# A change to a kernel

A Trainium2 kernel in raw Bass. Each change is traced through the code before it is run; then its result is given, and at the end why.

## The inputs

The reference program's inputs, by name, type and shape:

~~~text
dense_ctx: float32 [512, 16]
ids: int32 [512, 64]
tbl_0: float32 [12500, 16]
tbl_1: float32 [1000, 16]
tbl_2: float32 [1000, 16]
tbl_3: float32 [125000, 16]
tbl_4: float32 [12500, 16]
tbl_5: float32 [1250, 16]
tbl_6: float32 [12500, 16]
tbl_7: float32 [125000, 16]
tbl_8: float32 [1000, 16]
tbl_9: float32 [1250, 16]
tbl_10: float32 [125000, 16]
tbl_11: float32 [12500, 16]
tbl_12: float32 [1250, 16]
tbl_13: float32 [125000, 16]
tbl_14: float32 [1250, 16]
tbl_15: float32 [1000, 16]
tbl_16: float32 [1250, 16]
tbl_17: float32 [1250, 16]
tbl_18: float32 [12500, 16]
tbl_19: float32 [1000, 16]
tbl_20: float32 [12500, 16]
tbl_21: float32 [12500, 16]
tbl_22: float32 [12500, 16]
tbl_23: float32 [125000, 16]
tbl_24: float32 [1250, 16]
tbl_25: float32 [12500, 16]
tbl_26: float32 [125000, 16]
tbl_27: float32 [1000, 16]
tbl_28: float32 [1250, 16]
tbl_29: float32 [1000, 16]
tbl_30: float32 [125000, 16]
tbl_31: float32 [1250, 16]
tbl_32: float32 [125000, 16]
tbl_33: float32 [12500, 16]
tbl_34: float32 [125000, 16]
tbl_35: float32 [1000, 16]
tbl_36: float32 [1250, 16]
tbl_37: float32 [1000, 16]
tbl_38: float32 [12500, 16]
tbl_39: float32 [12500, 16]
tbl_40: float32 [1250, 16]
tbl_41: float32 [125000, 16]
tbl_42: float32 [125000, 16]
tbl_43: float32 [12500, 16]
tbl_44: float32 [1250, 16]
tbl_45: float32 [1000, 16]
tbl_46: float32 [12500, 16]
tbl_47: float32 [125000, 16]
tbl_48: float32 [12500, 16]
tbl_49: float32 [1000, 16]
tbl_50: float32 [125000, 16]
tbl_51: float32 [12500, 16]
tbl_52: float32 [12500, 16]
tbl_53: float32 [1000, 16]
tbl_54: float32 [12500, 16]
tbl_55: float32 [1250, 16]
tbl_56: float32 [1000, 16]
tbl_57: float32 [1000, 16]
tbl_58: float32 [1000, 16]
tbl_59: float32 [1250, 16]
tbl_60: float32 [12500, 16]
tbl_61: float32 [1250, 16]
tbl_62: float32 [1250, 16]
tbl_63: float32 [1000, 16]
W_top1: float32 [400, 512]
b_top1: float32 [512]
W_top2: float32 [512, 256]
b_top2: float32 [256]
W_top3: float32 [256, 1]
L0_rec_W0: float32 [4096, 128]
L0_rec_W1: float32 [8192, 128]
L0_rec_W2: float32 [8192, 128]
~~~

## The kernel

This version passes the check below.

~~~python
from contextlib import ExitStack
import numpy as np
import concourse.bass as bass
from concourse import mybir
ALU = mybir.AluOpType
ACT = mybir.ActivationFunctionType
AX = mybir.AxisListType
F32 = mybir.dt.float32
F32R = mybir.dt.float32r
I32 = mybir.dt.int32
P = 128
B = 512
F = 64
D = 16
N = 128
COLS = 512
SAMPLES = COLS // D
GROUPS = B // SAMPLES
TILES = COLS // P
TS = P // D
BLOCK = 4
BLOCKS = GROUPS // BLOCK
H1, H2 = 512, 256
QUAD = 4
QUADS = F // QUAD
SLOTS = TILES * QUADS
YBANKS = 4
ROTA = 5
ROTB = 4
TILES0 = [(kb, a) for kb in range(ROTB) for a in range(ROTA if kb == 0 else ROTA - 1)]
NT0 = len(TILES0)
ZBUFS = 3
ZHBUFS = 2
SPLIT = range(1, NT0, 2)
NSPLIT = len(SPLIT)
MIXED = [8]
DVE_QUADS = [q for q in range(QUADS) if q % 2 == 0]
ACT_QUADS = [q for q in range(QUADS) if q % 2 == 1 or q in MIXED]
POOL_QUADS = [q for q in range(QUADS) if q % 2 == 1][1:]
ND, NA, ADDS = len(DVE_QUADS), len(ACT_QUADS), len(POOL_QUADS)
TMPS = 3
FOLD_AFTER = {DVE_QUADS[1]: 0, DVE_QUADS[3]: 1, DVE_QUADS[4]: 2}
HIGH_SLOT = 5
LOW_SLOT = 10
XS3_SLOT = 4
XT_SLOT = 8
X_OUT_SLOT = 9
L0_SLOT = [18 + (n * 40) // (NT0 - 1) for n in range(NT0)]
Z_SLOT = [s - 8 for s in L0_SLOT]
ZHI_SLOT = [s - 6 for s in L0_SLOT]
ZLO_SLOT = [s - 4 for s in L0_SLOT]
COPY_SLOT = {2: 0, 3: 1, 4: 2}
HIGH0_SLOT = 59
LOW0_SLOT = 60
SUM_SLOT = 12
G_SLOT = 12
G_OUT_SLOT = 13
H_SLOT = 18
H_OUT_SLOT = 19
GX_USES = 2 + TILES
LEAD = 1
GX_END = GROUPS * GX_USES + BLOCKS - 2 + LEAD
def quads_before(quads, slot):
    return slot // QUADS * len(quads) + sum(q < slot % QUADS for q in quads)
AHEAD_D = LEAD - quads_before(DVE_QUADS, 1 - YBANKS)
AHEAD_A = LEAD - quads_before(ACT_QUADS, 1 - YBANKS)
def halves_done(k, quads):
    return k * (2 * TILES * ND) + 2 * (quads + AHEAD_D)
def act_done(k, quads):
    return k * (TILES * NA) + (quads + AHEAD_A)
def adds_done(k, adds):
    return k * (TILES * ADDS) + (adds + LEAD)
def folds_done(k, folds):
    return k * (3 * TILES) + (folds + LEAD)
def gx_count(k, block, uses):
    return k * GX_USES + block + (uses + LEAD)
def tmp_slot(t, a):
    return (t * (NA - 1) + a - 1) % TMPS
def in_loops(eng, group, phase):
    with eng.Fori(0, BLOCKS - 1, 1) as block:
        with eng.Fori(0, BLOCK, 1) as q:
            group(eng.snap(block * BLOCK + q), q, block, True)
        phase(block)
    last = BLOCKS - 1
    with eng.Fori(0, BLOCK - 1, 1) as q:
        group(eng.snap(q + last * BLOCK), q, last, True)
    group(GROUPS - 1, BLOCK - 1, last, False)
def dlrm(nc, tables, ids, id_base, mask, eye, w0a, w0b, w1, w2, dense, wt1, bt1, wt2, bt2, wt3, y):
    x_dram = nc.dram_tensor("x_scratch", (GROUPS, F, COLS), F32, kind="Internal").ap()
    with ExitStack() as ctx:
        def sb(name, shape, dt=F32):
            return ctx.enter_context(nc.sbuf_tensor(name, shape, dt))
        def psum(name, shape):
            return ctx.enter_context(nc.psum_tensor(name, shape, F32))
        def sem(name):
            return ctx.enter_context(nc.semaphore(name))
        h0sum = sb("h0sum", [P, B])
        h1sum = sb("h1sum", [P, SAMPLES + B])
        h2sum = sb("h2sum", [P, TS + B])
        ident = sb("ident", [P, P])
        rota = sb("rota", [P, ROTA, COLS])
        rotb = sb("rotb", [P, ROTB, COLS])
        w1_hi = sb("w1_hi", [P, F * N], F32R)
        w1_lo = sb("w1_lo", [P, F * N], F32R)
        w2_sb = sb("w2_sb", [P, F, N])
        w0 = sb("w0", [P, NT0 - NSPLIT, N])
        w0_hi = sb("w0_hi", [P, NSPLIT, N], F32R)
        w0_lo = sb("w0_lo", [P, NSPLIT, N], F32R)
        gbuf = sb("gbuf", [P, F, P + TS])
        base_sb = sb("base_sb", [P, D], I32)
        idx = sb("idx", [P, (GROUPS + 1) * D], I32)
        idx_now = sb("idx_now", [P, D], I32)
        raw = sb("raw", [P, D * D])
        xnext = sb("xnext", [P, TILES, F])
        xs = sb("xs", [P, TILES, F])
        mask_sb = sb("mask_sb", [P, TS])
        bd = sb("bd", [P, TS, F])
        z = sb("z", [P, ZBUFS, COLS])
        z_hi = sb("z_hi", [P, ZHBUFS, COLS], F32R)
        z_lo = sb("z_lo", [P, ZHBUFS, COLS], F32R)
        h0_hi = sb("h0_hi", [P, COLS], F32R)
        h0_lo = sb("h0_lo", [P, COLS], F32R)
        tmp = sb("tmp", [P, TMPS, QUAD * N])
        acc_d = sb("acc_d", [P, 2, QUAD * N])
        acc_p = sb("acc_p", [P, 2, QUAD * N])
        h1 = sb("h1", [P, TILES, N])
        yq = psum("yq", [P, YBANKS, QUAD * N])
        l0acc = psum("l0acc", [P, COLS])
        gx = psum("gx", [P, COLS])
        ids_in = sem("ids_in")
        idx_ready = sem("idx_ready")
        consts_in = sem("consts_in")
        w0_in = sem("w0_in")
        w0_summed = sem("w0_summed")
        w0_hi_ready = sem("w0_hi_ready")
        w0_ready = sem("w0_ready")
        w1_in = [sem("w1_in0"), sem("w1_in1")]
        w1_hi_ready = sem("w1_hi_ready")
        w1_lo_ready = sem("w1_lo_ready")
        w2_in = sem("w2_in")
        looked_up = sem("looked_up")
        idx_staged = sem("idx_staged")
        x_written = sem("x_written")
        xt_in = sem("xt_in")
        rotb_in = [sem(f"rotb_in{kb}") for kb in range(ROTB)]
        rota_in = [None] + [sem(f"rota_in{a}") for a in range(1, ROTA)]
        z_ready = sem("z_ready")
        z_used = sem("z_used")
        z_hi_ready = sem("z_hi_ready")
        z_lo_ready = sem("z_lo_ready")
        h0_hi_ready = sem("h0_hi_ready")
        h0_lo_ready = sem("h0_lo_ready")
        h0_summed = sem("h0_summed")
        xs_ready = sem("xs_ready")
        bd_ready = sem("bd_ready")
        y_ready = sem("y_ready")
        dve_half = sem("dve_half")
        act_quad = sem("act_quad")
        pool_add = sem("pool_add")
        fold = sem("fold")
        gx_ready = sem("gx_ready")
        gx_taken = sem("gx_taken")
        zeroed = sem("zeroed")
        first_x_out = sem("first_x_out")
        bd_zeroed = sem("bd_zeroed")
        weights_in = sem("weights_in")
        dense_turned = sem("dense_turned")
        dense_ready = sem("dense_ready")
        lin1 = sem("lin1")
        hid1_ready = sem("hid1_ready")
        lin2 = sem("lin2")
        hid2_ready = sem("hid2_ready")
        lin3 = sem("lin3")
        y_in_sbuf = sem("y_in_sbuf")
        y_out = sem("y_out")
        a_flat, b_flat = rota[:].rearrange("p a c -> p (a c)"), rotb[:].rearrange("p a c -> p (a c)")
        small = H1 + B + B // P * D
        wt1_sb = a_flat[:, 0:3 * H1].rearrange("p (k f) -> p k f", f=H1)
        wt2_sb = a_flat[:, 3 * H1:3 * H1 + H1 // P * H2].rearrange("p (k f) -> p k f", f=H2)
        wt1d_sb = b_flat[0:D, 0:H1]
        dense_t = b_flat[0:D, H1:H1 + B]
        dense_sb = b_flat[:, H1 + B:small].rearrange("p (b d) -> p b d", d=D)
        bt1_sb = b_flat[:, small:small + H1 // P]
        bt2_sb = b_flat[:, small + H1 // P:small + (H1 + H2) // P]
        wt3_sb = b_flat[:, small + (H1 + H2) // P:small + (H1 + 2 * H2) // P]
        hid1 = [acc_d[:, 0, :], acc_d[:, 1, :], acc_p[:, 0, :], acc_p[:, 1, :]]
        hid2 = [z[:, 0, :], z[:, 1, :]]
        y_sb = z[0:1, 2, :]
        lin2_bank = [gx, l0acc]
        w1_view = w1.rearrange("(i j) n -> j i n", j=P)
        w2_view = w2.rearrange("(i j) n -> j i n", j=P)
        start = gbuf[:].rearrange("p i b -> p (i b)")
        w0a_sb = start[:, 0:NT0 * N].rearrange("p (t n) -> p t n", n=N)
        w0b_sb = start[:, NT0 * N:2 * NT0 * N].rearrange("p (t n) -> p t n", n=N)
        ids_sb = start[:, 2 * NT0 * N:2 * NT0 * N + GROUPS * D].bitcast(I32)
        CH = F // 4
        stage = [w2_sb[:, 0:CH, :], w2_sb[:, CH:2 * CH, :]]
        block = ctx.enter_context(nc.Block())
        @block.sync
        def _(sp):
            for r in range(TILES):
                rows = slice(r * SAMPLES, (r + 1) * SAMPLES)
                sp.dma_start(ids_sb[rows, :].rearrange("s (g f) -> s g f", f=D),
                             ids[:, r * D:(r + 1) * D].rearrange("(g s) f -> s g f", s=SAMPLES)).then_inc(ids_in, 16)
            sp.dma_start(base_sb[:], id_base).then_inc(ids_in, 16)
            sp.dma_start(ident[:], eye).then_inc(consts_in, 16)
            sp.dma_start(mask_sb[:], mask).then_inc(consts_in, 16)
            sp.dma_start(w0a_sb, w0a).then_inc(w0_in, 16)
            sp.dma_start(w0b_sb, w0b).then_inc(w0_in, 16)
            for c in range(2):
                sp.dma_start(stage[c], w1_view[:, c * CH:(c + 1) * CH, :]).then_inc(w1_in[c], 16)
            def bring(g, z_done):
                sp.wait_ge(looked_up, g * (16 * D) + 16 * D)
                dst = x_dram[bass.ds(g, 1), :, :].rearrange("o (r f) (s d) -> (o r) s f d", f=D, d=D)
                for r in range(TILES):
                    sp.dma_start(dst[r], raw[r * SAMPLES:(r + 1) * SAMPLES, :].rearrange("s (f d) -> s f d", d=D)).then_inc(x_written, 16)
                sp.wait_ge(x_written, g * (16 * TILES) + 16 * TILES)
                if z_done is not None:
                    sp.wait_ge(z_ready, z_done)
                for h in range(2):
                    sp.dma_start(rota[h * F:(h + 1) * F, 0, :], x_dram[bass.ds(g, 1), :, :].rearrange("o f c -> (o f) c")).then_inc(xt_in, 16)
                sp.wait_ge(xt_in, g * 32 + 32)
                for kb in range(ROTB):
                    for h in range(2):
                        first = F - 2 * kb - (1 - h)
                        sp.dma_start(rotb[h * F:(h + 1) * F, kb, :], rota[first:first + F, 0, :]).then_inc(rotb_in[kb], 16)
                    for a in range(1, ROTA) if kb == 0 else ():
                        for h in range(2):
                            sp.dma_start(rota[h * F:(h + 1) * F, a, :], rota[8 * a:8 * a + F, 0, :]).then_inc(rota_in[a], 16)
            bring(0, None)
            bring(1, NT0 + LEAD)
            sp.wait_ge(w1_lo_ready, F // CH)
            sp.dma_start(w2_sb[:], w2_view).then_inc(w2_in, 16)
            with sp.Fori(1, GROUPS - 1, 1) as k:
                bring(k + 1, k * NT0 + (NT0 + LEAD))
            sp.wait_ge(z_ready, GROUPS * NT0 + LEAD)
            sp.dma_start(dense_sb, dense.rearrange("(b p) d -> p b d", p=P)).then_inc(weights_in, 16)
            sp.dma_start(wt1_sb, wt1[0:3 * P, :].rearrange("(k p) f -> p k f", p=P)).then_inc(weights_in, 16)
            sp.dma_start(wt1d_sb, wt1[3 * P:3 * P + D, :]).then_inc(weights_in, 16)
            sp.dma_start(wt2_sb, wt2.rearrange("(k p) f -> p k f", p=P)).then_inc(weights_in, 16)
            with nc.allow_non_contiguous_dma(reason="a few hundred words"):
                sp.dma_start(bt1_sb, bt1.rearrange("(k p) -> p k", p=P)).then_inc(weights_in, 16)
                sp.dma_start(bt2_sb, bt2.rearrange("(k p) -> p k", p=P)).then_inc(weights_in, 16)
                sp.dma_start(wt3_sb, wt3.rearrange("(k p) o -> p (k o)", p=P)).then_inc(weights_in, 16)
            sp.wait_ge(y_in_sbuf, 1)
            sp.dma_start(y.rearrange("b o -> o b"), y_sb).then_inc(y_out, 16)
            sp.wait_ge(y_out, 16)
        def lookups(first, last):
            for f in range(first, last):
                nc.gpsimd.indirect_dma_start(out=raw[:, f * D:(f + 1) * D], out_offset=None, in_=tables,
                                             in_offset=bass.IndirectOffsetOnAxis(ap=idx_now[:, f:f + 1], axis=0)).then_inc(looked_up, 16)
        @block.gpsimd
        def _(pool):
            def stage_idx(g):
                nc.gpsimd.tensor_copy(idx_now[:], idx[:, bass.ds(g * D, D)]).then_inc(idx_staged, 1)
                pool.wait_ge(idx_staged, g + 1)
            for s in (pool_add, bd_ready):
                nc.gpsimd.sem_inc(s, LEAD)
            nc.gpsimd.memset(idx[:, GROUPS * D:], 0)
            pool.wait_ge(ids_in, 16 * (TILES + 1))
            nc.gpsimd.tensor_tensor(idx[:, 0:GROUPS * D].rearrange("p (g f) -> p g f", f=D), ids_sb.rearrange("p (g f) -> p g f", f=D),
                                    base_sb[:].unsqueeze(1).to_broadcast([P, GROUPS, D]), ALU.add).then_inc(idx_ready, 1)
            pool.wait_ge(idx_ready, 1)
            stage_idx(0)
            lookups(0, D)
            nc.gpsimd.memset(bd[:], 0.0).then_inc(bd_zeroed, 1)
            pool.wait_ge(x_written, 16 * TILES)
            stage_idx(1)
            lookups(0, D)
            pool.wait_ge(bd_zeroed, 1)
            pool.wait_ge(zeroed, 3)
            pool.wait_ge(consts_in, 32)
            def group(k, q, block_, layer0):
                given = 0
                for t in range(TILES):
                    if layer0 and t == 0:
                        pool.wait_ge(x_written, k * (16 * TILES) + 2 * 16 * TILES)
                        stage_idx(k + 2)
                    for a, quad in enumerate(POOL_QUADS, 1):
                        scaled = ACT_QUADS.index(quad)
                        pool.wait_ge(act_quad, act_done(k, t * NA + scaled + 1))
                        if a > 1:
                            pool.wait_ge(pool_add, adds_done(k, t * ADDS + a - 1))
                        acc = acc_p[:, t % 2, :]
                        nc.gpsimd.tensor_tensor(acc, acc, tmp[:, tmp_slot(t, scaled), :], ALU.add).then_inc(pool_add, 1)
                        if a == ADDS:
                            pool.wait_ge(xs_ready, k * TILES + (t + 1 + LEAD))
                            pool.wait_ge(gx_ready, gx_count(k, block_, ([2, 4, 5, 6] if layer0 else [1, 3, 4, 5])[t]))
                            nc.gpsimd.tensor_tensor(bd[:], xs[:, t:t + 1, :].to_broadcast([P, TS, F]),
                                                    mask_sb[:].unsqueeze(2).to_broadcast([P, TS, F]), ALU.mult).then_inc(bd_ready, 1)
                        upto = min(D, -(-(t * ADDS + a) * D // ((TILES - 1) * ADDS)))
                        if layer0 and upto > given:
                            lookups(given, upto)
                            given = upto
            in_loops(pool, group, lambda block_: None)
            pool.wait_ge(looked_up, (GROUPS + 1) * 16 * D)
        @block.scalar
        def _(act):
            def copy(out, in_, done):
                nc.scalar.activation(out, in_, ACT.Copy).then_inc(done, 1)
            def high(g, part):
                cols = slice(0, 3 * P) if part == 0 else slice(3 * P, COLS)
                copy(h0_hi[:, cols], l0acc[:, cols], h0_hi_ready)
            def z_high(g, n):
                act.wait_ge(z_ready, g * NT0 + (n + 1 + LEAD))
                if not (isinstance(g, int) and g == 0 and n // 2 < ZHBUFS):
                    act.wait_ge(z_used, g * NT0 + max(0, n - 2 * ZHBUFS + 1))
                copy(z_hi[:, n // 2 % ZHBUFS, :], z[:, n % ZBUFS, :], z_hi_ready)
            def x_out(g, uses):
                act.wait_ge(gx_ready, uses)
                act.wait_ge(xs_ready, g * TILES + LEAD)
                copy(xnext[:], gx[:].rearrange("p (t h i) -> p t h i", h=2, i=F)[:, :, 0, :], gx_taken)
            for s in (gx_taken, h0_hi_ready, z_hi_ready):
                nc.scalar.sem_inc(s, LEAD)
            nc.scalar.sem_inc(act_quad, AHEAD_A)
            act.wait_ge(w0_summed, 4)
            copy(w0_hi[:], w0a_sb[:, 1:NT0:2, :], w0_hi_ready)
            for c in range(2):
                act.wait_ge(w1_in[c], 16)
                copy(w1_hi[:, c * CH * N:(c + 1) * CH * N], stage[c].rearrange("p i n -> p (i n)"), w1_hi_ready)
            for c in range(2, F // CH):
                act.wait_ge(w1_lo_ready, c - 1)
                act.dma_start(stage[c % 2], w1_view[:, c * CH:(c + 1) * CH, :]).then_inc(w1_in[c % 2], 16)
            for c in range(2, F // CH):
                act.wait_ge(w1_in[c % 2], 32)
                copy(w1_hi[:, c * CH * N:(c + 1) * CH * N], stage[c % 2].rearrange("p i n -> p (i n)"), w1_hi_ready)
            act.wait_ge(gx_ready, 1)
            copy(xnext[:], gx[:].rearrange("p (t h i) -> p t h i", h=2, i=F)[:, :, 0, :], first_x_out)
            for n in SPLIT:
                z_high(0, n)
            act.wait_ge(z_used, NT0)
            high(0, 0)
            def group(k, q, block_, layer0):
                uses = 0
                for s in range(SLOTS):
                    t, qd = s // QUADS, s % QUADS
                    if qd in ACT_QUADS:
                        a = ACT_QUADS.index(qd)
                        if a == 0:
                            act.wait_ge(xs_ready, k * TILES + (t + 1 + LEAD))
                            act.wait_ge(fold, folds_done(k, max(0, 3 * (t - 1) + 1)))
                            out = acc_p[:, t % 2, :]
                        else:
                            before = t * (NA - 1) + a - 1 - TMPS
                            if before < 0:
                                act.wait_ge(pool_add, adds_done(k, 0))
                                act.wait_ge(dve_half, halves_done(k, LEAD - AHEAD_D))
                            else:
                                tile, quad = before // (NA - 1), ACT_QUADS[before % (NA - 1) + 1]
                                if quad in MIXED:
                                    act.wait_ge(dve_half, halves_done(k, tile * ND + DVE_QUADS.index(quad) + 1))
                                else:
                                    act.wait_ge(pool_add, adds_done(k, tile * ADDS + POOL_QUADS.index(quad) + 1))
                            out = tmp[:, tmp_slot(t, a), :]
                        act.wait_ge(y_ready, k * SLOTS + (s + 1))
                        for m in range(QUAD):
                            i = qd * QUAD + m
                            ins = nc.scalar.activation(out[:, m * N:(m + 1) * N], yq[:, s % YBANKS, m * N:(m + 1) * N],
                                                       ACT.Copy, scale=xs[:, t, i:i + 1])
                        ins.then_inc(act_quad, 1)
                    if s == HIGH_SLOT:
                        act.wait_ge(h0_lo_ready, k * 2 + (1 + LEAD))
                        high(k, 1)
                    if layer0 and s == X_OUT_SLOT:
                        x_out(k + 1, gx_count(k, block_, 1))
                        uses += 1
                    if qd == G_OUT_SLOT:
                        uses += 1
                        act.wait_ge(gx_ready, gx_count(k, block_, uses))
                        copy(gbuf[:, :, bass.ds(q * (TILES * TS) + t * TS, TS)].rearrange("p i s -> p s i"),
                             gx[:].rearrange("p (s i) -> p s i", i=F), gx_taken)
                    if s == H_OUT_SLOT:
                        uses += 1
                        act.wait_ge(gx_ready, gx_count(k, block_, uses))
                        copy(h1sum[:, bass.ds(k * SAMPLES, SAMPLES)], gx[:, 0:SAMPLES], gx_taken)
                    for n in SPLIT if layer0 else ():
                        if s == ZHI_SLOT[n]:
                            z_high(k + 1, n)
                    if layer0 and s == HIGH0_SLOT:
                        act.wait_ge(z_used, k * NT0 + 2 * NT0)
                        act.wait_ge(y_ready, k * SLOTS + 3 * QUADS)
                        high(k + 1, 0)
            def phase(block_):
                act.wait_ge(gx_ready, gx_count(block_ * BLOCK + BLOCK, block_, 1))
                copy(h2sum[:, bass.ds(block_ * P, P)], gx[:, 0:P], gx_taken)
            in_loops(act, group, phase)
            act.wait_ge(dense_turned, 1)
            copy(dense_t, l0acc[0:D, :], dense_ready)
            act.wait_ge(gx_ready, GX_END + 1)
            copy(gbuf[:, :, P:].rearrange("p i s -> p s i"), gx[:].rearrange("p (s i) -> p s i", i=F), gx_taken)
            act.wait_ge(gx_ready, GX_END + 2)
            copy(h1sum[:, B:B + SAMPLES], gx[:, 0:SAMPLES], gx_taken)
            act.wait_ge(gx_ready, GX_END + 3)
            copy(h2sum[:, B - P:], gx[:, 0:P + TS], gx_taken)
            act.wait_ge(weights_in, 16 * 7)
            for m in range(H1 // P):
                act.wait_ge(lin1, m + 1)
                nc.scalar.activation(hid1[m], yq[:, m, :], ACT.Relu, bias=bt1_sb[:, m:m + 1]).then_inc(hid1_ready, 1)
            for m in range(H2 // P):
                act.wait_ge(lin2, m + 1)
                nc.scalar.activation(hid2[m], lin2_bank[m][:], ACT.Relu, bias=bt2_sb[:, m:m + 1]).then_inc(hid2_ready, 1)
        @block.vector
        def _(dve):
            def product(g, n):
                kb, a = TILES0[n]
                if a == 0:
                    dve.wait_ge(rotb_in[kb], g * 32 + 32)
                elif kb == 0:
                    dve.wait_ge(rota_in[a], g * 32 + 32)
                if not (isinstance(g, int) and g == 0 and n < ZBUFS):
                    dve.wait_ge(z_used, g * NT0 + max(0, n - ZBUFS + 1))
                nc.vector.tensor_tensor(z[:, n % ZBUFS, :], rotb[:, kb, :], rota[:, a, :], ALU.mult).then_inc(z_ready, 1)
            def z_low(g, n):
                dve.wait_ge(z_hi_ready, g * NSPLIT + (n // 2 + 1 + LEAD))
                half = n // 2 % ZHBUFS
                nc.vector.tensor_tensor(z_lo[:, half, :], z[:, n % ZBUFS, :], z_hi[:, half, :].bitcast(F32), ALU.subtract).then_inc(z_lo_ready, 1)
            def low(g, part):
                cols = slice(0, 3 * P) if part == 0 else slice(3 * P, COLS)
                dve.wait_ge(h0_hi_ready, g * 2 + (part + 1 + LEAD))
                nc.vector.tensor_tensor(h0_lo[:, cols], l0acc[:, cols], h0_hi[:, cols].bitcast(F32),
                                        ALU.subtract).then_inc(h0_lo_ready, 1)
            def sum_depths(g):
                nc.vector.tensor_reduce(h0sum[:, bass.ds(g * SAMPLES, SAMPLES)], l0acc[:].rearrange("p (s d) -> p s d", d=D),
                                        AX.X, ALU.add).then_inc(h0_summed, 1)
            def scalars(t):
                nc.vector.tensor_copy(xs[:, t, :], xnext[:, t, :]).then_inc(xs_ready, 1)
            for s in (h0_lo_ready, h0_summed, xs_ready, fold, z_ready, z_lo_ready):
                nc.vector.sem_inc(s, LEAD)
            nc.vector.memset(h1[:], 0.0).then_inc(zeroed, 1)
            nc.vector.memset(acc_d[:], 0.0).then_inc(zeroed, 1)
            nc.vector.memset(acc_p[:], 0.0).then_inc(zeroed, 1)
            dve.wait_ge(zeroed, 3)
            nc.vector.sem_inc(dve_half, 2 * AHEAD_D)
            dve.wait_ge(w0_in, 32)
            nc.vector.tensor_tensor(w0a_sb[0:F, 0, :], w0a_sb[0:F, 0, :], w0b_sb[0:F, 0, :], ALU.add).then_inc(w0_summed, 1)
            nc.vector.tensor_tensor(w0a_sb[F:P, NT0 - 1, :], w0a_sb[F:P, NT0 - 1, :], w0b_sb[F:P, NT0 - 1, :], ALU.add).then_inc(w0_summed, 1)
            nc.vector.tensor_tensor(w0a_sb[:, 1:ROTA - 1, :], w0a_sb[:, 1:ROTA - 1, :], w0b_sb[:, 1:ROTA - 1, :], ALU.add).then_inc(w0_summed, 1)
            nc.vector.tensor_tensor(w0a_sb[:, ROTA:NT0 - 1, :], w0a_sb[:, ROTA:NT0 - 1, :], w0b_sb[:, ROTA:NT0 - 1, :],
                                    ALU.add).then_inc(w0_summed, 1)
            dve.wait_ge(w0_summed, 4)
            nc.vector.tensor_copy(w0[:], w0a_sb[:, 0:NT0:2, :]).then_inc(w0_ready, 1)
            dve.wait_ge(w0_hi_ready, 1)
            nc.vector.tensor_tensor(w0_lo[:], w0a_sb[:, 1:NT0:2, :], w0_hi[:].bitcast(F32), ALU.subtract).then_inc(w0_ready, 1)
            def w1_low(c):
                cols = slice(c * CH * N, (c + 1) * CH * N)
                dve.wait_ge(w1_hi_ready, c + 1)
                nc.vector.tensor_tensor(w1_lo[:, cols], stage[c % 2].rearrange("p i n -> p (i n)"), w1_hi[:, cols].bitcast(F32),
                                        ALU.subtract).then_inc(w1_lo_ready, 1)
            for c in range(F // CH):
                w1_low(c)
            for n in range(NT0):
                product(0, n)
                if n - 1 in SPLIT:
                    z_low(0, n - 1)
            dve.wait_ge(first_x_out, 1)
            for t in range(TILES - 1):
                scalars(t)
            low(0, 0)
            def fold_step(k, t, step):
                par, acc, slot = (t + 1) % 2, acc_d[:, (t + 1) % 2, :], (t - 1) % TILES
                if step == 0:
                    dve.wait_ge(pool_add, adds_done(k, t * ADDS))
                    dve.wait_ge(dve_half, halves_done(k, t * ND))
                    nc.vector.tensor_tensor(acc, acc, acc_p[:, par, :], ALU.add).then_inc(fold, 1)
                elif step == 1:
                    dve.wait_ge(fold, folds_done(k, 3 * t + 1))
                    nc.vector.tensor_tensor(acc[:, 0:2 * N], acc[:, 0:2 * N], acc[:, 2 * N:4 * N], ALU.add).then_inc(fold, 1)
                else:
                    dve.wait_ge(fold, folds_done(k, 3 * t + 2))
                    nc.vector.tensor_tensor(h1[:, slot, :], acc[:, 0:N], acc[:, N:2 * N], ALU.add).then_inc(fold, 1)
            def group(k, q_, block_, layer0):
                for s in range(SLOTS):
                    t, q = s // QUADS, s % QUADS
                    if q - 1 in MIXED:
                        j = DVE_QUADS.index(q - 1)
                        dve.wait_ge(act_quad, act_done(k, t * NA + ACT_QUADS.index(q - 1) + 1))
                        dve.wait_ge(dve_half, halves_done(k, t * ND + j))
                        acc = acc_d[:, t % 2, :]
                        nc.vector.tensor_tensor(acc, acc, tmp[:, tmp_slot(t, ACT_QUADS.index(q - 1)), :], ALU.add).then_inc(dve_half, 2)
                    if q in DVE_QUADS and q not in MIXED:
                        j = DVE_QUADS.index(q)
                        dve.wait_ge(y_ready, k * SLOTS + (s + 1))
                        if j == 0:
                            dve.wait_ge(xs_ready, k * TILES + (t + 1 + LEAD))
                            dve.wait_ge(fold, folds_done(k, 3 * t))
                        for m in range(QUAD):
                            i = q * QUAD + m
                            part, out = yq[:, s % YBANKS, m * N:(m + 1) * N], acc_d[:, t % 2, m * N:(m + 1) * N]
                            if j == 0:
                                ins = nc.vector.tensor_scalar(out, part, xs[:, t, i:i + 1], None, ALU.mult)
                            else:
                                if m % 2 == 0:
                                    dve.wait_ge(dve_half, halves_done(k, t * ND + j - 1) + (m // 2 + 1))
                                ins = nc.vector.scalar_tensor_tensor(out=out, in0=part, scalar=xs[:, t, i:i + 1], in1=out,
                                                                     op0=ALU.mult, op1=ALU.add)
                            if m % 2 == 1:
                                ins.then_inc(dve_half, 1)
                    if s == XS3_SLOT:
                        dve.wait_ge(act_quad, act_done(k, 0))
                        dve.wait_ge(dve_half, halves_done(k, 0))
                        dve.wait_ge(bd_ready, k * TILES + LEAD)
                        scalars(TILES - 1)
                    if s == LOW_SLOT:
                        low(k, 1)
                    if s == SUM_SLOT:
                        sum_depths(k)
                    if q in FOLD_AFTER:
                        if FOLD_AFTER[q] == 2:
                            dve.wait_ge(gx_ready, gx_count(k, block_, 0) if t == 0 else gx_count(k, block_, (3 if layer0 else 2) + t - 1))
                        fold_step(k, t, FOLD_AFTER[q])
                    if layer0:
                        for n in range(NT0):
                            if s == Z_SLOT[n]:
                                product(k + 1, n)
                            if s == ZLO_SLOT[n] and n in SPLIT:
                                z_low(k + 1, n)
                        if t == TILES - 1 and q in COPY_SLOT:
                            c = COPY_SLOT[q]
                            dve.wait_ge(act_quad, act_done(k, (c + 1) * NA))
                            dve.wait_ge(dve_half, halves_done(k, (c + 1) * ND))
                            dve.wait_ge(bd_ready, k * TILES + (c + 1 + LEAD))
                            dve.wait_ge(gx_taken, gx_count(k, block_, 1))
                            scalars(c)
                        if s == LOW0_SLOT:
                            low(k + 1, 0)
            in_loops(dve, group, lambda block_: None)
            dve.wait_ge(gx_ready, GX_END)
            for step in range(3):
                fold_step(GROUPS, 0, step)
            dve.wait_ge(lin3, 1)
            nc.vector.tensor_copy(y_sb, yq[0:1, 0, :]).then_inc(y_in_sbuf, 1)
        @block.tensor
        def _(pe):
            def turn(g, taken):
                pe.wait_ge(xt_in, g * 32 + 32)
                if taken is not None:
                    pe.wait_ge(gx_taken, taken)
                for t in range(TILES):
                    ins = nc.tensor.transpose(gx[:, t * P:(t + 1) * P], rota[:, 0, t * P:(t + 1) * P], ident[:])
                ins.then_inc(gx_ready, 1)
            def contract0(g, n):
                if n == 0 and not (isinstance(g, int) and g == 0):
                    pe.wait_ge(h0_lo_ready, g * 2 + LEAD)
                    pe.wait_ge(h0_summed, g + LEAD)
                if n in SPLIT:
                    pe.wait_ge(z_lo_ready, g * NSPLIT + (n // 2 + 1 + LEAD))
                    hi = z_hi[:, n // 2 % ZHBUFS, :]
                    nc.tensor.matmul(l0acc[:], w0_hi[:, n // 2, :], hi, start=False, stop=False)
                    nc.tensor.matmul(l0acc[:], w0_lo[:, n // 2, :], hi, start=False, stop=False)
                    nc.tensor.matmul(l0acc[:], w0_hi[:, n // 2, :], z_lo[:, n // 2 % ZHBUFS, :], start=False, stop=False).then_inc(z_used, 1)
                else:
                    pe.wait_ge(z_ready, g * NT0 + (n + 1 + LEAD))
                    nc.tensor.matmul(l0acc[:], w0[:, n // 2, :], z[:, n % ZBUFS, :],
                                     start=(n == 0), stop=(n == NT0 - 1)).then_inc(z_used, 1)
            def g_product(t):
                nc.tensor.matmul(gx[:], h1[:, (t - 1) % TILES, :], bd[:].rearrange("p s i -> p (s i)"),
                                 start=True, stop=True).then_inc(gx_ready, 1)
            def sum_h1():
                for t in range(TILES):
                    ins = nc.tensor.matmul(gx[:, t * TS:(t + 1) * TS], h1[:, t, :], mask_sb[:], start=True, stop=True)
                ins.then_inc(gx_ready, 1)
            pe.wait_ge(consts_in, 32)
            turn(0, None)
            pe.wait_ge(w0_ready, 2)
            for n in range(NT0):
                contract0(0, n)
            pe.wait_ge(w1_lo_ready, F // CH)
            pe.wait_ge(zeroed, 3)
            pe.wait_ge(first_x_out, 1)
            pe.wait_ge(bd_zeroed, 1)
            def group(k, q_, block_, layer0):
                uses = 0
                for s in range(SLOTS):
                    t, q = s // QUADS, s % QUADS
                    if q == 0:
                        pe.wait_ge(h0_lo_ready, k * 2 + (LEAD + (1 if t < TILES - 1 else 2)))
                    before = s - YBANKS
                    if before % QUADS in DVE_QUADS and before % QUADS not in MIXED:
                        pe.wait_ge(dve_half, halves_done(k, quads_before(DVE_QUADS, before + 1)))
                    else:
                        pe.wait_ge(act_quad, act_done(k, quads_before(ACT_QUADS, before + 1)))
                    lhs = slice(t * P, (t + 1) * P)
                    rhs = slice(q * QUAD * N, (q + 1) * QUAD * N)
                    bank = yq[:, s % YBANKS, :]
                    nc.tensor.matmul(bank, h0_hi[:, lhs], w1_hi[:, rhs], start=True, stop=False)
                    nc.tensor.matmul(bank, h0_hi[:, lhs], w1_lo[:, rhs], start=False, stop=False)
                    nc.tensor.matmul(bank, h0_lo[:, lhs], w1_hi[:, rhs], start=False, stop=True).then_inc(y_ready, 1)
                    if layer0:
                        if s == XT_SLOT:
                            turn(k + 1, gx_count(k, block_, uses))
                            uses += 1
                        for n in range(NT0):
                            if s == L0_SLOT[n]:
                                contract0(k + 1, n)
                    if q == G_SLOT:
                        pe.wait_ge(gx_taken, gx_count(k, block_, uses))
                        pe.wait_ge(fold, folds_done(k, 3 * t + 3))
                        pe.wait_ge(bd_ready, k * TILES + (t + LEAD))
                        g_product(t)
                        uses += 1
                    if s == H_SLOT:
                        pe.wait_ge(gx_taken, gx_count(k, block_, uses))
                        sum_h1()
                        uses += 1
            def phase(block_):
                pe.wait_ge(w2_in, 16)
                pe.wait_ge(gx_taken, gx_count(block_ * BLOCK + BLOCK, block_, 0))
                layer2(P)
            def layer2(samples):
                for i in range(F):
                    ins = nc.tensor.matmul(gx[:, 0:samples], w2_sb[:, i, :], gbuf[:, i, 0:samples], start=(i == 0), stop=(i == F - 1))
                ins.then_inc(gx_ready, 1)
            in_loops(pe, group, phase)
            def lin1_term(ms, weight, features, last=False):
                for m in ms:
                    ins = nc.tensor.matmul(yq[:, m, :], weight[:, m * P:(m + 1) * P], features, start=weight is first_weight, stop=last)
                    if last:
                        ins.then_inc(lin1, 1)
            first_weight = wt1_sb[:, 0, :]
            all_m = range(H1 // P)
            pe.wait_ge(weights_in, 16 * 7)
            pe.wait_ge(h0_lo_ready, GROUPS * 2 + LEAD)
            pe.wait_ge(h0_summed, GROUPS + LEAD)
            for c in range(B // P):
                ins = nc.tensor.transpose(l0acc[0:D, c * P:(c + 1) * P], dense_sb[:, c, :], ident[:])
            ins.then_inc(dense_turned, 1)
            pe.wait_ge(dve_half, halves_done(GROUPS, 0))
            pe.wait_ge(act_quad, act_done(GROUPS, 0))
            lin1_term(all_m, first_weight, h0sum[:])
            pe.wait_ge(gx_taken, GX_END)
            pe.wait_ge(fold, folds_done(GROUPS, 3))
            pe.wait_ge(bd_ready, GROUPS * TILES + LEAD)
            g_product(0)
            pe.wait_ge(dense_ready, 1)
            lin1_term(all_m[:2], wt1d_sb, dense_t)
            pe.wait_ge(gx_taken, GX_END + 1)
            sum_h1()
            lin1_term(all_m[2:], wt1d_sb, dense_t)
            pe.wait_ge(gx_taken, GX_END + 2)
            layer2(P + TS)
            lin1_term(all_m, wt1_sb[:, 1, :], h1sum[:, SAMPLES:])
            pe.wait_ge(gx_taken, GX_END + 3)
            lin1_term(all_m, wt1_sb[:, 2, :], h2sum[:, TS:], last=True)
            for m in range(H2 // P):
                for n in all_m:
                    pe.wait_ge(hid1_ready, n + 1)
                    ins = nc.tensor.matmul(lin2_bank[m][:], wt2_sb[:, n, m * P:(m + 1) * P], hid1[n], start=(n == 0), stop=(n == all_m[-1]))
                ins.then_inc(lin2, 1)
            for m in range(H2 // P):
                pe.wait_ge(hid2_ready, m + 1)
                ins = nc.tensor.matmul(yq[0:1, 0, :], wt3_sb[:, m:m + 1], hid2[m], start=(m == 0), stop=(m == H2 // P - 1))
            ins.then_inc(lin3, 1)
def kernel(**inputs):
    import concourse.bacc as _bacc
    from concourse.bass_utils import run_bass_kernel_spmd as _run
    a = {name: np.ascontiguousarray(x) for name, x in inputs.items()}
    tables = np.concatenate([a[f"tbl_{f}"] for f in range(F)], axis=0)
    starts = np.cumsum([0] + [a[f"tbl_{f}"].shape[0] for f in range(F - 1)]).astype(np.int32)
    id_base = np.repeat(starts.reshape(TILES, D), SAMPLES, axis=0)
    part = np.arange(P)
    shift = np.stack([2 * kb + (part < F) for kb in range(ROTB)], 1)
    first = np.stack([(part + 8 * r) % F for _, r in TILES0], 1)
    second = np.stack([(part - shift[:, kb]) % F for kb, _ in TILES0], 1)
    w0 = a["L0_rec_W0"]
    mask = (part[:, None] // D == np.arange(TS)).astype(np.float32)
    arrays = {
        "tables": tables, "ids": a["ids"], "id_base": id_base, "mask": mask, "eye": np.eye(P, dtype=np.float32),
        "w0a": w0[first * F + second], "w0b": w0[second * F + first], "w1": a["L0_rec_W1"], "w2": a["L0_rec_W2"],
        "dense": a["dense_ctx"], "wt1": a["W_top1"], "bt1": a["b_top1"], "wt2": a["W_top2"], "bt2": a["b_top2"], "wt3": a["W_top3"],
    }
    nc = _bacc.Bacc("TRN2", target_bir_lowering=False, num_devices=1)
    args = [nc.dram_tensor(f"{n}_dram", x.shape, mybir.dt.from_np(x.dtype), kind="ExternalInput").ap() for n, x in arrays.items()]
    args.append(nc.dram_tensor("y_dram", (B, 1), F32, kind="ExternalOutput").ap())
    dlrm(nc, *args)
    r = _run(nc, [{f"{n}_dram": x for n, x in arrays.items()}], core_ids=[0])
    return r.results[0]["y_dram"]
~~~

## The check

Each version is built for the chip and then run in the instruction-level simulator with its race detector on. The run must end, and the outputs must be finite and agree with the reference within bounds. A version can fail by a data race, a semaphore race, a deadlock, NaN or inf, wrong values, a read of memory that it has not written, or a refusal by the build. The simulator fills memory that was never written with NaN and refuses most reads of bytes that still belong to an earlier tile.

## Change 1, to the kernel above

~~~diff
--- before.py
+++ after.py
@@ -44,7 +44,7 @@
 LOW_SLOT = 10
 XS3_SLOT = 4
 XT_SLOT = 8
-X_OUT_SLOT = 9
+X_OUT_SLOT = 8
 L0_SLOT = [18 + (n * 40) // (NT0 - 1) for n in range(NT0)]
 Z_SLOT = [s - 8 for s in L0_SLOT]
 ZHI_SLOT = [s - 6 for s in L0_SLOT]
@@ -59,6 +59,8 @@
 H_OUT_SLOT = 19
 GX_USES = 2 + TILES
 LEAD = 1
+XPARTS = 2
+X_WRITTEN = 16 * TILES * XPARTS
 GX_END = GROUPS * GX_USES + BLOCKS - 2 + LEAD
 def quads_before(quads, slot):
     return slot // QUADS * len(quads) + sum(q < slot % QUADS for q in quads)
@@ -210,11 +212,14 @@
             for c in range(2):
                 sp.dma_start(stage[c], w1_view[:, c * CH:(c + 1) * CH, :]).then_inc(w1_in[c], 16)
             def bring(g, z_done):
-                sp.wait_ge(looked_up, g * (16 * D) + 16 * D)
                 dst = x_dram[bass.ds(g, 1), :, :].rearrange("o (r f) (s d) -> (o r) s f d", f=D, d=D)
-                for r in range(TILES):
-                    sp.dma_start(dst[r], raw[r * SAMPLES:(r + 1) * SAMPLES, :].rearrange("s (f d) -> s f d", d=D)).then_inc(x_written, 16)
-                sp.wait_ge(x_written, g * (16 * TILES) + 16 * TILES)
+                src = raw[:].rearrange("s (f d) -> s f d", d=D)
+                for part in range(XPARTS):
+                    fields = slice(part * D // XPARTS, (part + 1) * D // XPARTS)
+                    sp.wait_ge(looked_up, g * (16 * D) + 16 * fields.stop)
+                    for r in range(TILES):
+                        sp.dma_start(dst[r][:, fields, :], src[r * SAMPLES:(r + 1) * SAMPLES, fields, :]).then_inc(x_written, 16)
+                sp.wait_ge(x_written, g * X_WRITTEN + X_WRITTEN)
                 if z_done is not None:
                     sp.wait_ge(z_ready, z_done)
                 for h in range(2):
@@ -264,7 +269,7 @@
             stage_idx(0)
             lookups(0, D)
             nc.gpsimd.memset(bd[:], 0.0).then_inc(bd_zeroed, 1)
-            pool.wait_ge(x_written, 16 * TILES)
+            pool.wait_ge(x_written, X_WRITTEN)
             stage_idx(1)
             lookups(0, D)
             pool.wait_ge(bd_zeroed, 1)
@@ -274,7 +279,7 @@
                 given = 0
                 for t in range(TILES):
                     if layer0 and t == 0:
-                        pool.wait_ge(x_written, k * (16 * TILES) + 2 * 16 * TILES)
+                        pool.wait_ge(x_written, k * X_WRITTEN + 2 * X_WRITTEN)
                         stage_idx(k + 2)
                     for a, quad in enumerate(POOL_QUADS, 1):
                         scaled = ACT_QUADS.index(quad)
@@ -303,8 +308,7 @@
                 copy(h0_hi[:, cols], l0acc[:, cols], h0_hi_ready)
             def z_high(g, n):
                 act.wait_ge(z_ready, g * NT0 + (n + 1 + LEAD))
-                if not (isinstance(g, int) and g == 0 and n // 2 < ZHBUFS):
-                    act.wait_ge(z_used, g * NT0 + max(0, n - 2 * ZHBUFS + 1))
+                act.wait_ge(z_used, g * NT0 + max(0, n - 2 * ZHBUFS + 1))
                 copy(z_hi[:, n // 2 % ZHBUFS, :], z[:, n % ZBUFS, :], z_hi_ready)
             def x_out(g, uses):
                 act.wait_ge(gx_ready, uses)
@@ -326,8 +330,6 @@
                 copy(w1_hi[:, c * CH * N:(c + 1) * CH * N], stage[c % 2].rearrange("p i n -> p (i n)"), w1_hi_ready)
             act.wait_ge(gx_ready, 1)
             copy(xnext[:], gx[:].rearrange("p (t h i) -> p t h i", h=2, i=F)[:, :, 0, :], first_x_out)
-            for n in SPLIT:
-                z_high(0, n)
             act.wait_ge(z_used, NT0)
             high(0, 0)
             def group(k, q, block_, layer0):
@@ -411,7 +413,7 @@
                     dve.wait_ge(z_used, g * NT0 + max(0, n - ZBUFS + 1))
                 nc.vector.tensor_tensor(z[:, n % ZBUFS, :], rotb[:, kb, :], rota[:, a, :], ALU.mult).then_inc(z_ready, 1)
             def z_low(g, n):
-                dve.wait_ge(z_hi_ready, g * NSPLIT + (n // 2 + 1 + LEAD))
+                dve.wait_ge(z_hi_ready, (g - 1) * NSPLIT + (n // 2 + 1 + LEAD))
                 half = n // 2 % ZHBUFS
                 nc.vector.tensor_tensor(z_lo[:, half, :], z[:, n % ZBUFS, :], z_hi[:, half, :].bitcast(F32), ALU.subtract).then_inc(z_lo_ready, 1)
             def low(g, part):
@@ -450,8 +452,6 @@
                 w1_low(c)
             for n in range(NT0):
                 product(0, n)
-                if n - 1 in SPLIT:
-                    z_low(0, n - 1)
             dve.wait_ge(first_x_out, 1)
             for t in range(TILES - 1):
                 scalars(t)
@@ -542,8 +542,11 @@
                 if n == 0 and not (isinstance(g, int) and g == 0):
                     pe.wait_ge(h0_lo_ready, g * 2 + LEAD)
                     pe.wait_ge(h0_summed, g + LEAD)
-                if n in SPLIT:
-                    pe.wait_ge(z_lo_ready, g * NSPLIT + (n // 2 + 1 + LEAD))
+                if isinstance(g, int) and g == 0:
+                    pe.wait_ge(z_ready, n + 1 + LEAD)
+                    nc.tensor.matmul(l0acc[:], w0a_sb[:, n, :], z[:, n % ZBUFS, :], start=(n == 0), stop=(n == NT0 - 1)).then_inc(z_used, 1)
+                elif n in SPLIT:
+                    pe.wait_ge(z_lo_ready, (g - 1) * NSPLIT + (n // 2 + 1 + LEAD))
                     hi = z_hi[:, n // 2 % ZHBUFS, :]
                     nc.tensor.matmul(l0acc[:], w0_hi[:, n // 2, :], hi, start=False, stop=False)
                     nc.tensor.matmul(l0acc[:], w0_lo[:, n // 2, :], hi, start=False, stop=False)
@@ -561,9 +564,10 @@
                 ins.then_inc(gx_ready, 1)
             pe.wait_ge(consts_in, 32)
             turn(0, None)
-            pe.wait_ge(w0_ready, 2)
+            pe.wait_ge(w0_summed, 4)
             for n in range(NT0):
                 contract0(0, n)
+            pe.wait_ge(w0_ready, 2)
             pe.wait_ge(w1_lo_ready, F // CH)
             pe.wait_ge(zeroed, 3)
             pe.wait_ge(first_x_out, 1)
~~~

### Trace

1. The hunks, in the diff's order.
- `X_OUT_SLOT` goes from 9 to 8: the ACT copy of `gx` into `xnext`.
- `XPARTS = 2` and `X_WRITTEN = 16*4*2 = 128` are new constants.
- `bring` writes `raw` to `x_dram` in two halves of 8 fields. Each half has its own wait on `looked_up`, and 8 DMAs now increment `x_written`.
- The Pool waits on `x_written` are scaled to 128 per group.
- `z_high` loses its exemption for group 0, and the ACT loop `z_high(0, n)` is removed.
- `z_low` and the `z_lo_ready` wait use `(g - 1) * NSPLIT`, and the DVE calls `z_low(0, ...)` are removed.
- PE `contract0(0, n)` uses fp32 `w0a_sb[:, n, :]` with `z`. The wait `w0_ready >= 2` moves after the loop, and `w0_summed >= 4` takes its place.

2. `X_OUT_SLOT`. PE issues `turn(k + 1, ...)` at slot 8 after that slot's three matmuls, and it waits only on `xt_in` and `gx_taken`. ACT at slot 8 first scales quad 8 (it is in `MIXED`), then `x_out` waits `gx_ready >= gx_count(k, block, 1)`. Could PE need something ACT does only after `x_out`? Up to the transposes of slot 8, PE needs only quads of slots 4 and earlier. `bring(k+1)` needs `z_ready` of the group before and `looked_up`, both from earlier work. For `xnext`, the last reader is `scalars(3)` at DVE slot 4. `x_out` waits `xs_ready >= (k+1)*4 + 1`, and for k=0 that is 5: lead 1, three initial copies, one at slot 4. The overwrite is ordered.

3. fp32 layer 0 for group 0. NT0 = 5 + 3*4 = 17 and NSPLIT = 8. `w0a_sb[:, n, :]` is [128,128] fp32 in `gbuf`, and `z` is [128,512] fp32. The output is one 2 KiB bank. `start` is set at n=0 and `stop` at n=16, so the operands are legal. Who writes `w0a_sb` before the read? One DMA, counted whole by DVE together with the one into `w0b_sb` (`w0_in >= 32`), then four in-place adds, each with a `w0_summed` increment; PE waits for 4. Every weight tile is finished there: tile 0 and tile 16 are added on half the partitions, as `w0` takes them too.

4. Lifetime of `w0a_sb`. The bytes are overwritten by ACT's `gbuf` copy at `G_OUT_SLOT` in group 0. ACT has waited `z_used >= NT0` (17), and each of the 17 matmuls increments `z_used` once. DVE's reads for `w0` and `w0_lo` precede its `w1_low` work, which ACT also depends on through `w1_lo_ready` and the later products. This closes.

5. `z` reuse in group 0. `product(0, n)` for n>=3 waits `z_used >= n-2`, so matmul n-3 is complete. At n=3 the wait is 1. `product(1, 0)` waits `z_used >= 17`. ACT and DVE no longer read `z` in group 0, so nothing else needs cover.

6. Counts after the removed loops. `z_hi_ready` starts at 1. `z_high(1,1)` makes it 2, and `z_low(1,1)` waits 0*8 + 0 + 1 + 1 = 2. For g=1, n=15 the wait is 9 and the value is 1+8 = 9. For g=15, n=15 it is 14*8+8+1 = 121, equal to 1+15*8. `z_lo_ready` matches in the same way. `z_high(1,5)` reuses half 0 after `z_used >= 17+2`, so matmuls n=1 are done. `z_lo` half 0 is covered through `z_hi_ready`, which follows that wait.

7. Waits lost with the removed blocks. The removed ACT loop waited on `z_ready` and `z_used`; the next line `act.wait_ge(z_used, NT0)` is stronger. PE waits `w0_ready >= 2` before any group, so `w0_hi`, `w0_lo` and `w0` are ready for g=1. For a cycle at the start: PE needs `xt_in`, `w0_summed`, `z_ready`; DVE products need `rotb_in`, `rota_in`, `z_used`; ACT needs `w1_lo_ready` before the `gx` copy. None of those waits on a later PE step.

8. `rota[:, 0, :]` overwritten by `bring(1, 18)`. It waits `z_ready >= 18`, so the products are all done. `product(0,16)` waited `z_used >= 14`, and PE matmuls complete in program order after `turn(0)`. It closes.

9. `x_written`. Eight DMAs of 16 per group make 128. SP waits `g*128 + 128`, and Pool waits 128 and `k*128 + 256`. All of these are full totals of everything issued so far, because SP waits before group g+1's DMAs. No partial count is awaited here. Overwriting `raw` by the next lookups follows the full total, for both halves.

10. `looked_up`. Pool issues `lookups(0, D)`: 16 indirect DMAs, each `.then_inc(looked_up, 16)`, with no wait between them. The old wait was `g*256 + 256`, the total of all issued, since the next group's lookups need `x_written` of this one. The new first wait, for part 0, is `g*256 + 16*8 = g*256 + 128`; for g=0 that is 128. Must those 128 come from fields 0..7?

11. All sixteen DMAs may be in flight together. The Trainium skill's DMA page says each SDMA engine posts its own +1, that an intermediate value does not tell which bytes landed, and that two in-flight DMAs sharing one semaphore can satisfy a wait before the earlier one has landed. It also says DMAs through one queue are not ordered in their writes, and nothing orders different engines. So 128 can be made from, say, 15 increments each of fields 0..7 plus 8 from field 8, while one engine's rows of fields 0..7 are missing.

12. Does another line close it? In the loops Pool spreads lookups over tiles: with ADDS=7, `upto` is -(-(t*7+a)*16 // 21), and all 16 fields are issued by t=2. Between them stand waits on `act_quad`, `pool_add`, `xs_ready`, `gx_ready`, never on `looked_up`. In the prologue the 16 are back to back. SP then reads `raw` columns 0..127 with nothing but this wait. The rest of the code shows the contrast: `rotb_in[kb]` and `rota_in[a]` are separate semaphores for DMAs of one queue, and every other shared DMA semaphore is awaited at its total. Nothing closes it.

13. Part 1 waits `g*256 + 256`, a full total, and is sound.

14. Weighing. The fp32 path, the shifted counts and slot 8 hold. The wait `looked_up >= g*256 + 128` can be met by increments of fields 8..15 in place of those of fields 0..7. It is met first at `bring(0, None)`. The forecast is a semaphore race report on `looked_up`; the unordered read of `raw` is its consequence. The remaining doubt is whether the detector treats DMAs of the one Pool queue as completing in order.

Verdict before the run: it fails with a semaphore race (chance of passing: 24 in 100).

### Result

The version failed with a semaphore race.

~~~text
SemaphoreRace: SP (I-64) waits for semaphore $112 looked_up >= 128, which can be met by Pool (I-239) (incremented it to 16), Pool (I-242) (incremented it to 32), Pool (I-245) (incremented it to 48), Pool (I-248) (incremented it to 64), Pool (I-251) (incremented it to 80), Pool (I-254) (incremented it to 96), Pool (I-257) (incremented it to 112), Pool (I-260) (incremented it to 128) and also by Pool (I-263) (incremented it to 144), Pool (I-266) (incremented it to 160), Pool (I-269) (incremented it to 176), Pool (I-272) (incremented it to 192), Pool (I-275) (incremented it to 208), Pool (I-278) (incremented it to 224), Pool (I-281) (incremented it to 240), Pool (I-284) (incremented it to 256): on hardware the wait may pass after either.
~~~

## Trying a fix

Steps 10 to 12 found it: `looked_up >= 128` at SP (I-64) counts Pool I-239 to I-260, fields 0..7, but I-263 to I-284, fields 8..15, can fill it. Each half needs its own semaphore, awaited at its total; that keeps the early first half.

~~~diff
--- before.py
+++ after.py
@@ -141,5 +141,5 @@
         w1_lo_ready = sem("w1_lo_ready")
         w2_in = sem("w2_in")
-        looked_up = sem("looked_up")
+        looked_up = [sem(f"looked_up{part}") for part in range(XPARTS)]
         idx_staged = sem("idx_staged")
         x_written = sem("x_written")
@@ -217,5 +217,5 @@
                 for part in range(XPARTS):
                     fields = slice(part * D // XPARTS, (part + 1) * D // XPARTS)
-                    sp.wait_ge(looked_up, g * (16 * D) + 16 * fields.stop)
+                    sp.wait_ge(looked_up[part], g * (16 * D // XPARTS) + 16 * D // XPARTS)
                     for r in range(TILES):
                         sp.dma_start(dst[r][:, fields, :], src[r * SAMPLES:(r + 1) * SAMPLES, fields, :]).then_inc(x_written, 16)
@@ -254,5 +254,5 @@
             for f in range(first, last):
                 nc.gpsimd.indirect_dma_start(out=raw[:, f * D:(f + 1) * D], out_offset=None, in_=tables,
-                                             in_offset=bass.IndirectOffsetOnAxis(ap=idx_now[:, f:f + 1], axis=0)).then_inc(looked_up, 16)
+                                             in_offset=bass.IndirectOffsetOnAxis(ap=idx_now[:, f:f + 1], axis=0)).then_inc(looked_up[f * XPARTS // D], 16)
         @block.gpsimd
         def _(pool):
@@ -299,5 +299,6 @@
                             given = upto
             in_loops(pool, group, lambda block_: None)
-            pool.wait_ge(looked_up, (GROUPS + 1) * 16 * D)
+            for done in looked_up:
+                pool.wait_ge(done, (GROUPS + 1) * (16 * D // XPARTS))
         @block.scalar
         def _(act):
~~~

Each semaphore gains 8*16 = 128 per group, and SP waits `g*128 + 128`, its full total. The next group's lookups follow Pool's wait on `x_written`, hence both SP waits. Pool's last waits become 17*128 = 2176 each. The halves touch disjoint columns of `raw`. One more semaphore is used. The main risk is a fault in the fp32 layer 0 or the shifted counts that the first stop hid; recounting them shows none. Chance of passing: 88 in 100.

The patched version passed the check.

The run confirms the patch in the simulator, with the fp32 layer 0, the shifted counts and slot 8 in place; the patched version was not run on a chip. The patch cures the fault: each wait on `looked_up[part]` is now a full total. It adds no wait before the first half's copy and gives up no part of the change. Its cost is one semaphore and one more wait at the end of Pool's program. A semaphore for each half is not the only cure: by the rule for such waits, Pool could instead wait for the first half's full count before it issues the lookups of fields 8..15, which would order their increments after the ones that SP counts. That form was not run.

## Why change 1 failed

The deciding rule is on the Trainium skill's DMA page: a DMA semaphore counts engines that finish independently, so DMAs in flight on one semaphore can fill an earlier one's count. The passing kernel waited for `g * (16 * D) + 16 * D`, the full total, because `x_written` holds the next lookups back. By that page a chip could be harmed too, with stale or unwritten rows sent to `x_dram`; this was not run on a chip.

The trace in hindsight. The forecast before the first run was right, and steps 10 to 12 decided it. The example in step 11 recounts to 8 * 15 + 8 = 128. The result settles the doubt in step 14: the detector does not treat the DMAs of the Pool queue as completing in order. The patched version keeps the fp32 group 0, the shifted `(g - 1) * NSPLIT` counts and slot 8, so in the simulator those closures held; that settles nothing about the chip.

To carry over. When a change splits one wait for a batch of DMAs into waits for parts of it, check for each wait that every increment it does not count is ordered after the wait, or after the increments that it counts. An increment that is ordered after neither can meet the wait in place of a counted one.
